# A change to a kernel

A Trainium2 kernel in raw Bass. Each change is traced through the code before it is run; then its result is given, and at the end why.

## The inputs

From the reference program:

~~~python
kernel_name = 'mk_perceiver_d1_seqx_r2_ca53b5'
~~~

The reference program's inputs, by name, type and shape:

~~~text
x: float32 [8, 64, 512]
ctx_1024: float32 [8, 1601, 512]
mask_BxS2_ik0: int32 [8, 1601]
L0_xattn_q_w: float32 [512, 512]
L0_xattn_q_b: float32 [512]
L0_xattn_k_w: float32 [512, 512]
L0_xattn_k_b: float32 [512]
L0_xattn_v_w: float32 [512, 512]
L0_xattn_v_b: float32 [512]
L0_attn_W_q: float32 [512, 512]
L0_ffn_gate_w: float32 [512, 8]
L0_ffn_gate_b: float32 [8]
L0_ffn_w1: float32 [8, 512, 2048]
L0_ffn_b1: float32 [8, 2048]
L0_ffn_w2: float32 [8, 2048, 512]
L0_ffn_b2: float32 [8, 512]
~~~

## The kernel

This version passes the check below. Parts that the changes do not touch are left out, as marked.

~~~python
from contextlib import ExitStack
import concourse.bass as bass
from concourse import mybir
ALU = mybir.AluOpType
ACT = mybir.ActivationFunctionType
AX = mybir.AxisListType
F32 = mybir.dt.float32
F32R = mybir.dt.float32r
BF16 = mybir.dt.bfloat16
I32 = mybir.dt.int32
U32 = mybir.dt.uint32
P = 128
BANK = 512
B, S, D = 8, 64, 512
LASTB = B - 1
T = B * S
TT = T // P
C = D // P
# ... lines 19 to 22 left out
KP = KT * P
KC = 400
NKC = 4
LKP = LK + LK % 2
CC = KP // NKC
# ... lines 28 to 30 left out
FC = 4
# ... lines 32 to 36 left out
HI, LO_TAIL, LO_MAIN = slice(0, SLOTS), slice(SLOTS, SLOTS + TAIL), slice(SLOTS + TAIL, 2 * SLOTS)
# ... lines 38 to 40 left out
B_HI, B_LO, B_HI2 = slice(0, E), slice(32, 32 + E), slice(64, 64 + E)
LOWEST = -3.0e38
def steps_of(last):
    steps = []
    for h in range(2):
        v = [("v", h, j) for j in range((KT + 1) // 2)]
        k = [] if h and last else [("k", 1 - h, j) for j in range(2 * NKC)]
# ... lines 48 to 70 left out
MINE = slice(0, EARLY * P)
# ... lines 72 to 76 left out
FIRST_K = 2 * NKC
FIRST_C, REST_C = slice(0, C // 2), slice(C // 2, C)
# ... lines 79 to 96 left out
def count(b, last, step):
    return NW * b + FIRST_K + ITEMS[last].index(step) + 1
def keys(k):
    return slice(KC * k, KC * (k + 1) if k < NKC - 1 else LKP)
def wide(bank, k):
    return bank[:, 0:keys(k).stop - KC * k]
# ... lines 103 to 111 left out
def before_bank(b, last, step):
# ... lines 113 to 116 left out
    return NW * b + FIRST_K + max(ITEMS[0].index(RING[0][other]) + 1 - NW, q - 3)
def pt_before(j):
    last = j - PTD if j >= PTD else max(m for m in range(NPT) if m % PTD == j) - NPT
    return last + 1 + PTD
def layer(nc, x, ctxT, mask, qwT, kwT, vwT, wqT, bias3, v_b, gate_w, gate_b, w1, b1, w2, b2, out):
    with ExitStack() as top:
        def sem(name):
            return top.enter_context(nc.semaphore(name))
        def sb(stack, name, shape, dt):
            return stack.enter_context(nc.sbuf_tensor(name, shape, dt))
        x_rows = nc.dram_tensor("x_rows", (E * CAP, D), F32).ap()
        y_rows = nc.dram_tensor("y_rows", (LASTE * SLOTS, D), F32).ap()
        x_by_expert = x_rows.rearrange("(e s) d -> e s d", e=E)
        y_by_expert = y_rows.rearrange("(e s) d -> e s d", e=LASTE)
        work = [top.enter_context(nc.psum_tensor(f"work{i}", [P, BANK], F32)) for i in range(4)]
        ptp = [top.enter_context(nc.psum_tensor(f"ptp{i}", [P, BANK], F32)) for i in range(3)]
        pv = top.enter_context(nc.psum_tensor("pv", [P, BANK], F32))
        ident = sb(top, "ident", [P, P], F32)
        ones = sb(top, "ones", [P, P], F32)
        qT = sb(top, "qT", [P, C, T], F32)
        biasT = sb(top, "biasT", [P, 3 * C], F32)
        stat = sb(top, "stat", [P, 64], F32)
        rsum = sb(top, "rsum", [P, B, 8], F32)
        rtok = sb(top, "rtok", [P, TT, 16], F32)
        xs = sb(top, "xs", [P, TT, D], F32)
        hn = sb(top, "hn", [P, TT, D], F32)
        with ExitStack() as m:
            kw = [sb(m, f"kw_{n}", [P, C, D], F32R) for n in ("hi", "lo")]
            vw = [sb(m, f"vw_{n}", [P, C, D], F32R) for n in ("hi", "lo")]
            cx = [sb(m, f"cx_{n}", [P, C, KP], F32R) for n in ("hi", "lo")]
            kk = [sb(m, f"kk_{n}", [P, 2, LKP], F32R) for n in ("hi", "lo")]
            pr = sb(m, "pr", [P, 4, KP], F32)
            negmask = sb(m, "negmask", [P, LKP], BF16)
            raw = sb(m, "raw", [P, 2, C, CC], F32)
            qbd = [sb(m, f"qbd_{n}", [P, 2, P], F32R) for n in ("hi", "lo")]
            folded = sb(m, "folded", [P, 2 * P], F32)
            summed = sb(m, "summed", [P, 2 * P], F32)
            smx = sb(m, "smx", [P, 8, NKC], F32)
            nmx = sb(m, "nmx", [P, 8], F32)
# ... lines 156 to 163 stand in the diff
                qwraw = sb(m2, "qwraw", [P, C, D], F32)
            qw_lo = sb(m, "qw_lo", [P, C, D], F32R)
            kwraw = sb(m, "kwraw", [P, C, D // 2], F32)
            brow = sb(m, "brow", [3 * C, P], F32)
        with ExitStack() as m:
            hT = sb(m, "hT", [P, C, T], F32)
            gT = sb(m, "gT", [P, C, T], F32)
            gw = sb(m, "gw", [P, C, E], F32)
            gb = sb(m, "gb", [P, TT, E], F32)
            b1r = sb(m, "b1r", [P, P], F32)
            b2raw = sb(m, "b2raw", [BK, D], F32)
            b2s = sb(m, "b2s", [BK, D], F32R)
            w1raw = sb(m, "w1raw", [P, 2, C, 512], F32)
            w2raw = sb(m, "w2raw", [P, 2, FC, D], F32)
            with ExitStack() as m2:
                y_out_rows = sb(m2, "y_out_rows", [P, ST, D], F32)
                y_low_rows = sb(m2, "y_low_rows", [P, D], F32)
            ys = [sb(m, f"y_{n}", [P, ST, D], F32R) for n in ("hi", "lo")]
# ... lines 182 to 190 left out
            before = sb(m, "before", [P, P], BF16)
# ... lines 192 to 202 left out
            xrow = sb(m, "xrow", [P, ST, D], F32)
# ... lines 204 to 215 left out
            with ExitStack() as m2:
                got_rows = sb(m2, "got_rows", [P, 2, TT, D], F32)
            xn = [sb(m, f"xn_{n}", [P, TT, D], F32R) for n in ("hi", "lo")]
            w1s = [sb(m, f"w1_{n}", [P, 2, C, 512], F32R) for n in ("hi", "lo")]
            hf = sb(m, "hf", [P, FC, SLOTS], F32)
            w2s = [sb(m, f"w2_{n}", [P, 2, FC, D], F32R) for n in ("hi", "lo")]
            with ExitStack() as m2:
                pre = sb(m2, "pre", [P, TT, P], F32)
# ... lines 224 to 227 left out
        wq2 = raw[:].rearrange("p a c n -> p (a c n)")[:, 0:C * D].rearrange("p (c n) -> p c n", c=C)
        vb = hn[:, TT - 1]
        qw = [qw_hi, qw_lo]
        vwraw = pr[:, 1:3, 0:D * C // 2].rearrange("p a (b n) -> p a b n", n=D)
        ld_x, ld_b = sem("x_loaded"), sem("biases_loaded")
        ld_qw, ld_vw = sem("q_weight_loaded"), sem("v_weight_loaded")
# ... lines 234 to 239 left out
        consts = sem("constants_ready")
# ... lines 241 to 244 left out
        t_full = sem("pre_psum_full")
        t_out = sem("pre_psum_drained")
        q_hi, q_lo = sem("q_weight_hi"), sem("q_weight_lo")
        xt_lo = sem("x_turned_lo")
        w_hi, w_lo = sem("weight_hi"), sem("weight_lo")
        c_hi, c_lo = sem("context_hi"), sem("context_lo")
# ... lines 251 to 253 left out
        kv_hi = sem("keys_values_hi")
        w_free = sem("work_bank_drained")
# ... lines 256 to 264 left out
        ld2 = [sem(f"late_load{i}") for i in range(6)]
# ... lines 266 to 292 left out
        yb = ptp + [pv]
        turn_banks = [work[1], work[2], yb[2], work[3]]
        def sum_bank(last, g):
            return work[3] if last and g == 3 else pv
        def scattered(ph, e):
            return 0 if ph == 0 else 1 + E * (ph - 1) + e
        last_banks = [yb[2], yb[3], work[0], work[1]]
# ... lines 300 to 311 left out
        def _(sp):
            def load_chunk(b, k, first=False):
                if not first:
                    own(sp, c_lo, NKC * b + k - 1)
                src = ctxT[b:b + 1] if isinstance(b, int) else ctxT[bass.ds(b, 1)]
                sp.dma_start(raw[:, k % 2], src[:, :, k * CC:(k + 1) * CC].rearrange(
                    "o (c p) n -> p (o c) n", p=P)).then_inc(ld_raw[k % 2], 16)
            def load_mask(b):
                src = mask[b:b + 1, :] if isinstance(b, int) else mask[bass.ds(b, 1), :]
                sp.dma_start(pr[:, 0, 0:LK].bitcast(I32), src.broadcast_to([P, LK])).then_inc(ld_mask, 16)
            sp.dma_start(brow[:], bias3).then_inc(ld_b, 16)
            def load_kw(h):
                cols = slice(h * D // 2, (h + 1) * D // 2)
                sp.wait_ge(kw0_lo, 1)
                sp.wait_ge(w_lo, 1)
                sp.dma_start(kwraw[:], kwT[:, cols].rearrange("(c p) n -> p c n", p=P)).then_inc(ld_kw[h], 16)
            for cs, kw_sem, c_sem in ((FIRST_C, ld_kw0, ld_c0), (REST_C, ld_kw[0], ld_raw[0])):
                rows = slice(cs.start * P, cs.stop * P)
                sp.dma_start(kwraw[:, cs], kwT[rows, 0:D // 2].rearrange("(c p) n -> p c n", p=P)
                             ).then_inc(kw_sem, 16)
# ... lines 332 to 338 stand in the diff
            for a in range(2):
                sp.dma_start(vwraw[:, a], vwT[a * D // 2:(a + 1) * D // 2, :].rearrange("(b p) n -> p b n", p=P)
# ... lines 341 to 347 stand in the diff
                sp.dma_start(x_by_expert[e, T:CAP], x[0:CAP - T]).then_inc(x_init, 16)
            for b in range(LASTB):
                for k in range(NKC):
                    load_chunk(b + 1, k)
                first_rows(b)
                own(sp, pt_full, NPT * b + 3 * TPH)
                load_mask(b + 1)
            first_rows(LASTE)
            sp.wait_ge(c_lo, NKC * B)
            sp.dma_start(wq2, wqT.rearrange("(c p) n -> p c n", p=P)).then_inc(ld2[1], 16)
            sp.wait_ge(w_free, count(LASTB, 1, ("v", 1, TPH - 1)))
            sp.dma_start(b1r[:], b1.rearrange("e (k j) -> (e k) j", j=P)).then_inc(ld2[4], 16)
            sp.dma_start(gw[:], gate_w.rearrange("(c p) n -> p c n", p=P)).then_inc(ld2[2], 16)
            sp.dma_start(gb[:], gate_b.broadcast_to([P, TT * E])).then_inc(ld2[3], 16)
            for i in range(BK // E):
                sp.dma_start(b2raw[i * E:(i + 1) * E, :], b2).then_inc(ld2[5], 16)
            def load_w1(ph, e, p, first=False):
                s, n = p % 2, e + E * ph
                if not first:
                    own(sp, w1_lo, NP * n + p - 1)
                src = w1[e:e + 1] if isinstance(e, int) else w1[bass.ds(e, 1)]
                sp.dma_start(w1raw[:, s], src[:, :, p * 512:(p + 1) * 512].rearrange(
                    "o (c p) n -> p (o c) n", p=P)).then_inc(ld_w1[s], 16)
            def load_w2(ph, e, p, first=False):
                s, n = p % 2, e + E * ph
                if not first:
                    own(sp, w2_lo, NP * n + p - 1)
                src = w2[e:e + 1] if isinstance(e, int) else w2[bass.ds(e, 1)]
                sp.dma_start(w2raw[:, s], src[:, p * 512:(p + 1) * 512, :].rearrange(
                    "o (c p) n -> p (o c) n", p=P)).then_inc(ld_w2[s], 16)
            def load_x(ph, e):
                n = e + E * ph
                own(sp, xg_full, 2 * n)
                src = x_by_expert[e:e + 1] if isinstance(e, int) else x_by_expert[bass.ds(e, 1)]
                low, mid, high = ph * SLOTS, ph * SLOTS + P, (ph + 1) * SLOTS
                sp.dma_start(xrow[:, 0], src[:, low:mid, :].rearrange("o p d -> p (o d)")).then_inc(ld_xr, 16)
                sp.dma_start(xrow[0:TAIL, 1], src[:, mid:high, :].rearrange("o p d -> p (o d)")).then_inc(ld_xr, 16)
            def expert(ph, e, fresh=False, last=False):
                for p in range(NP):
# ... lines 387 to 391 left out
                    if p == 1 and not last:
                        if fresh:
                            sp.wait_ge(x_sent, 16 * 2 * TT)
# ... lines 395 to 404 left out
            def crowded_experts(ph):
                experts(ph)
                if ph == BLOCKS - 1:
                    sp.wait_ge(y_out, TT * (scattered(ph, LASTE) + 2))
            overflow(sp, crowded_experts)
            for t in range(TT):
                sp.wait_ge(y_out, TT + t + 1)
                sp.dma_start(out[t * P:(t + 1) * P, :], xs[:, t]).then_inc(stored, 16)
            sp.wait_ge(stored, 16 * TT)
        @block.gpsimd
        def _(pool):
            pool.memset(ident[:], 0.0).then_inc(consts, 1)
            pool.memset(ones[:], 1.0).then_inc(consts, 1)
            pool.wait_ge(consts, 2)
            pool.affine_select(out=ident[:], in_=ident[:], compare_op=ALU.not_equal, fill=1.0, base=0,
                               pattern=[[-1, P]], channel_multiplier=1).then_inc(consts, 1)
            for q in qbd:
                pool.memset(q[:].bitcast(F32), 0.0).then_inc(consts, 1)
            pool.memset(pr[:, :, LKP:KP], 0.0).then_inc(consts, 1)
            pool.wait_ge(consts, 6)
            def ctx_lo(b, k):
                own(pool, c_hi, NKC * b + k + 1)
# ... lines 427 to 440 stand in the diff
            pool.sem_inc(att_over, 1)
            pool.wait_ge(att_over, 4)
            pool.memset(pre[:], 0.0).then_inc(zeroed, 1)
            pool.iota(iota_e[:], pattern=[[0, TT], [1, E]], base=0, channel_multiplier=0,
                      allow_small_or_imprecise_dtypes=True).then_inc(zeroed, 1)
            pool.iota(iota_s[:], pattern=[[1, SLOTS]], base=1, channel_multiplier=0,
                      allow_small_or_imprecise_dtypes=True).then_inc(zeroed, 1)
            pool.iota(slot_id[:], pattern=[[SLOTS, BLOCKS], [P, ST]], base=1, channel_multiplier=1,
                      allow_small_or_imprecise_dtypes=True).then_inc(zeroed, 1)
            pool.wait_ge(zeroed, 4)
            pool.tensor_scalar(slot_id[TAIL:P, :, 1], slot_id[TAIL:P, :, 1], -float(TAIL), None,
                               ALU.add).then_inc(zeroed, 1)
# ... lines 453 to 460 left out
            for t in range(EARLY):
                pool.wait_ge(x_hi, t + 1)
                pool.tensor_tensor(xn[1][:, t], hn[:, t], xn[0][:, t].bitcast(F32), ALU.subtract).then_inc(x_lo, 1)
            pool.wait_ge(rows_done, 1)
            pool.wait_ge(x_init, 16 * 2 * E)
            for k in range(2):
                for t in range(TT):
                    pool.indirect_dma_start(x_rows, bass.IndirectOffsetOnAxis(ap=row_i[:, k, t:t + 1], axis=0),
                                            hn[:, t], None).then_inc(x_sent, 16)
# ... lines 470 to 482 left out
        def _(act):
            def copy(dst, src, signal):
                act.activation(dst, src, ACT.Copy).then_inc(signal, 1)
            def ctx_hi(b, k):
                act.wait_ge(ld_raw[k % 2], 16 * (2 * b + k // 2 + 1))
                copy(cx[0][:, :, k * CC:(k + 1) * CC], raw[:, k % 2], c_hi)
            def root(o, ts):
                act.wait_ge(var_done, o)
                act.activation(stat[:, 44 + ts[0]:45 + ts[-1]], stat[:, 40 + ts[0]:41 + ts[-1]],
                               ACT.Sqrt).then_inc(root_done, 1)
            def key_hi(h, j, bank):
                k, m = j // 2, j % 2
                act.activation(kk[0][:, m, keys(k)], wide(work[bank], k), ACT.Identity,
                               bias=biasT[:, C + 2 * h + m:C + 2 * h + m + 1]).then_inc(kv_hi, 1)
            def kv_item(b, last, step):
# ... lines 498 to 502 left out
                else:
                    n = min(2, KT - 2 * j)
                    src = by_pair((ptp if spare(step) else work)[bank], n)
                    dst = value_parts(vv, j, n)[0]
                    act.activation(dst[0], src[0], ACT.Copy)
                    copy(dst[1], src[1], kv_hi)
            def first_keys(js):
                for j in js:
                    act.wait_ge(w_full, j + 1)
                    key_hi(0, j, j % 4)
            act.wait_ge(consts, 2)
            act.activation(stat[:, 60:61], ones[:, 0:1], ACT.Sqrt)
            act.wait_ge(t_full, 1)
            copy(biasT[:], pv[:, 0:3 * C], t_out)
            first = slice(0, D // 2)
            act.wait_ge(ld_kw0, 16)
            copy(kw[0][:, FIRST_C, first], kwraw[:, FIRST_C], kw0_hi)
            act.wait_ge(ld_c0, 16)
            copy(cx[0][:, FIRST_C, 0:CC], raw[:, 0, FIRST_C], c0_hi)
            act.wait_ge(ld_kw[0], 16)
            copy(kw[0][:, REST_C, first], kwraw[:, REST_C], w_hi)
            act.wait_ge(ld_raw[0], 16)
            copy(cx[0][:, REST_C, 0:CC], raw[:, 0, REST_C], c_hi)
            ctx_hi(0, 1)
            act.wait_ge(t_out, 1)
# ... lines 528 to 546 stand in the diff
                act.wait_ge(t_full, C + 2 + c)
                act.activation(qT[:, c], yb[c][:], ACT.Identity, bias=biasT[:, c:c + 1]).then_inc(q_done, 1)
                if c == 1:
                    act.wait_ge(ld_kw[1], 16)
                    copy(kw[0][:, :, D // 2:D], kwraw[:], w_hi)
            def exponentials(b, r):
                act.wait_ge(nmx_done, 8 * b + r + 1)
                row = pr[:, r % 4, 0:LKP]
                total = rsum[:, b, r:r + 1] if isinstance(b, int) else rsum[:, bass.ds(b, 1), r]
                act.activation(row, row, ACT.Exp, bias=nmx[:, r:r + 1], accum_out=total).then_inc(exp_done, 1)
            def pt_item(b, j):
# ... lines 558 to 560 left out
                copy(pt[:, j % PTD, 0:n, :, 0, :],
# ... lines 562 to 569 left out
            LAST_READ = {(CC * (k + 1) - 1) // (2 * P): k for k in range(NKC)}
            def body(b, last=False):
                for step in STEPS[last]:
# ... lines 573 to 575 left out
                    if kind == "v" and a == 1 and j in LAST_READ and not last:
                        ctx_hi(b + 1, LAST_READ[j])
# ... lines 578 to 590 left out
            act.activation(stat[:, 60:61], ones[:, 0:1], ACT.Sqrt)
            def w1_part(ph, e, p, fresh=False):
# ... lines 593 to 596 left out
                copy(w1s[0][:, s], w1raw[:, s], w1_hi)
            def w2_part(ph, e, p, fresh=False):
# ... lines 599 to 602 left out
                copy(w2s[0][:, s], w2raw[:, s], w2_hi)
            def turned(k, t, bank):
                act.wait_ge(m_full, filled(f"turn{k}_{t}"))
                copy(hT[:, :, t * P:(t + 1) * P], bank[:].rearrange("p (c n) -> p c n", c=C), m_out)
            def early_query(m_):
                act.wait_ge(m_full, filled(f"q0_{m_}"))
                copy(gT[:, m_, MINE], work[m_ - 1][:, MINE], m_out)
            def tokens_hi(t):
                act.wait_ge(ln2, TT + t + 1)
                copy(xn[0][:, t], hn[:, t], x_hi)
# ... lines 613 to 616 left out
            copy(b1T[:], pv[:, 0:P], m_out)
# ... lines 618 to 625 left out
            copy(gT[:, :, EARLY * P:T], work[3][:].rearrange("p (c n) -> p c n", c=C), m_out)
# ... lines 627 to 635 left out
            def gathered(n):
                for i in range(2):
                    act.wait_ge(xg_full, 2 * n + i + 1)
                    copy(xg[:, 2 * i:2 * i + 2, 0], yb[2 + i][:, 0:2 * SLOTS].rearrange("p (c n) -> p c n", c=2), xg_hi)
            def outputs(ph, e):
# ... lines 641 to 646 left out
                for i in range(ST):
                    copy(ys[0][:, i], yb[i][:], y_hi)
            def output_rows(e):
# ... lines 650 to 652 left out
                copy(y_low_rows[0:TAIL], yb[1][TAIL:P, :], y_low)
                copy(y_out_rows[:, 0], yb[0][:], y_main)
            def expert(ph, e, fresh=False, first=False, last=False):
                n = e + E * ph
                def low_part(p, f):
# ... lines 658 to 661 left out
                    col = 16 * e + FC * p + f
                    bias = b1T[:, col:col + 1] if isinstance(e, int) else b1T[:, bass.ds(col, 1)]
                    act.activation(hf[:, f], work[f][:, SLOTS:2 * SLOTS], ACT.Identity, bias=bias).then_inc(h_part, 1)
# ... lines 665 to 699 left out
            act.wait_ge(ld2[5], 16 * (BK // E))
            copy(b2s[:], b2raw[:], b2_hi)
# ... lines 702 to 704 left out
        def _(pe):
# ... lines 706 to 716 left out
            pe.wait_ge(consts, 3)
            pe.wait_ge(ld_b, 16)
            pe.transpose(pv[:, 0:3 * C], brow[:], ident[0:3 * C, 0:3 * C]).then_inc(t_full, 1)
            def key_item(b, h, j, bank):
                k, m = j // 2, j % 2
                if m == 0:
                    pe.wait_ge(c_lo, NKC * b + k + 1)
                products(wide(bank, k), lambda i, c: kw[i][:, c, (2 * h + m) * P:(2 * h + m + 1) * P],
                         lambda i, c: cx[i][:, c, keys(k)]).then_inc(w_full, 1)
            def value_item(h, j, bank):
                for n in range(min(2, KT - 2 * j)):
                    kt = 2 * j + n
                    last = products(bank[:, n * 2 * P:(n + 1) * 2 * P],
                                    lambda i, c: cx[i][:, c, kt * P:(kt + 1) * P],
                                    lambda i, c: vw[i][:, c, h * 2 * P:(h + 1) * 2 * P])
                last.then_inc(w_full, 1)
            def score_pair(b, last, a, k):
# ... lines 734 to 736 left out
                pe.wait_ge(w_free, before_bank(b, last, both[1]))
                for i, j in PASSES:
                    for rt in range(2):
                        rows = slice(2 * HD * rt, 2 * HD * (rt + 1))
                        ins = pe.matmul(wide(work[bank_of(last, both[rt])], k), qbd[i][rows, cc, :],
                                        kk[j][rows, cc, keys(k)], start=(i, j) == (0, 0), stop=(i, j) == (1, 0))
                        if (i, j) == (1, 0):
                            ins.then_inc(w_full, 1)
            def turn_rows_of(t, bank):
                for c in range(C):
                    last = pe.transpose(bank[:, c * P:(c + 1) * P], qT[:, c, t * P:(t + 1) * P], ident[:])
                return last
            def turn_tile(t, bank):
                for c in range(C):
                    last = pe.transpose(bank[:, c * P:(c + 1) * P], hn[:, t, c * P:(c + 1) * P], ident[:])
# ... lines 752 to 754 left out
            def item(b, last, step):
                kind, a, k = step
                bank = (ptp if spare(step) else work)[bank_of(last, step)]
# ... lines 758 to 761 left out
                if not spare(step):
                    pe.wait_ge(w_free, before_bank(b, last, step))
                elif k >= PTD:
                    pe.wait_ge(w_free, count(b, last, ("v", a, k - PTD)))
                if kind == "k":
                    key_item(b + 1 if a == 0 else b, a, k, bank)
# ... lines 768 to 775 left out
                elif kind == "q":
                    if k == 0:
                        pe.wait_ge(ld2[1], 16)
                        pe.wait_ge(w_free, count(b, last, ("n", 0, EARLY - 1)))
                    early_query(k, bank).then_inc(w_full, 1)
            READY = {(0, 0): ((kw0_hi, w_hi), (c0_hi, c_hi)), (0, 1): ((c0_lo, c_lo),), (1, 0): ((kw0_lo, w_lo),)}
            for i, j in PASSES:
                for half, cs in enumerate((FIRST_C, REST_C)):
                    for ready in READY[i, j]:
                        pe.wait_ge(ready[half], 1)
                    for m in range(2):
                        for c in range(cs.start, cs.stop):
                            first, final = c == 0 and (i, j) == PASSES[0], c == C - 1 and (i, j) == PASSES[-1]
                            last = pe.matmul(work[m][:, 0:KC], kw[i][:, c, m * P:(m + 1) * P], cx[j][:, c, 0:KC],
                                             start=first, stop=final)
                            if final:
# ... lines 792 to 804 stand in the diff
            pe.wait_ge(q_lo, 1)
            for m_ in range(C):
                products(yb[m_][:], lambda i, c: qw[i][:, c, m_ * P:(m_ + 1) * P],
                         lambda i, c: xnT[i][:, c]).then_inc(t_full, 1)
            pe.wait_ge(w_lo, 3)
            pe.sem_inc(pt_used, PTD)
            def turn(b, last, j):
                g, first = j // TPH, 2 * (j % TPH)
                pe.wait_ge(pt_lo, NPT * b + pt_before(j))
                if j % (2 * TPH) == 0:
                    pe.wait_ge(w_free, count(b, last, ("v", g // 2, TPH - 1)))
                if j % TPH == 0:
                    pe.wait_ge(exp_done, 8 * b + 2 * g + 2)
                for n in range(min(2, KT - first)):
                    for rt in range(2):
                        ins = pe.transpose(ptp[j % PTD][:, (2 * n + rt) * P:(2 * n + rt + 1) * P],
                                            pr[:, (2 * g + rt) % 4, (first + n) * P:(first + n + 1) * P], ident[:])
                ins.then_inc(pt_full, 1)
            def weigh(b, last, j):
# ... lines 824 to 828 left out
                elif first == 0:
                    pe.wait_ge(w_free, count(b, last, ITEMS[last][-1]))
# ... lines 831 to 860 left out
            def self_values(t, bank):
                pe.wait_ge(pre_done, 2 * (t + 1))
                pe.matmul(bank[:], pre[:, t], hn[:, t], start=True, stop=True).then_inc(m_full, 1)
            def logits(t):
                pe.wait_ge(m_out, copied(f"turn1_{t}"))
                bank = work[0] if t < EARLY else yb[1]
                return plain(bank[:, t * E:(t + 1) * E], lambda c: hT[:, c, t * P:(t + 1) * P], lambda c: gw[:, c])
            pe.wait_ge(w_free, count(LASTB, 1, ITEMS[1][-1]))
            early_query(1, work[0]).then_inc(m_full, 1)
# ... lines 870 to 872 left out
            pe.wait_ge(ld2[4], 16)
            pe.wait_ge(pv_free, 4 * B)
            pe.transpose(pv[:, 0:P], b1r[:], ident[:]).then_inc(m_full, 1)
            for m_ in range(2, C):
                early_query(m_, work[m_ - 1]).then_inc(m_full, 1)
# ... lines 878 to 880 left out
            for t in range(EARLY):
                self_scores(t, work[t])
# ... lines 883 to 886 left out
            for m_ in range(C):
                last = plain(work[3][:, m_ * P:(m_ + 1) * P], lambda c: wq2[:, c, m_ * P:(m_ + 1) * P],
# ... lines 889 to 896 left out
            pe.wait_ge(ld2[2], 16)
# ... lines 898 to 903 left out
            def earlier_tokens(ts, bank):
                for t in ts:
# ... lines 906 to 924 left out
            earlier_tokens(range(EARLY), work[1])
# ... lines 926 to 928 left out
            earlier_tokens(range(EARLY, TT), work[2])
# ... lines 930 to 935 left out
            def turn_tokens(n):
                pe.wait_ge(ld_xr, 32 * n)
                for st, rows in ((0, P), (1, TAIL)):
                    for c in range(C):
                        dst = yb[2 + c // 2][:, (c % 2) * SLOTS + st * P:(c % 2) * SLOTS + st * P + rows]
                        last = pe.transpose(dst, xrow[0:rows, st, c * P:(c + 1) * P], ident[0:rows, 0:rows])
# ... lines 942 to 970 left out
            def hidden(n, p, fresh=False):
# ... lines 972 to 975 left out
                for f in range(FC):
                    if not fresh:
                        pe.wait_ge(h_sum, FC * (NP * n + p) + f - 3)
                    for c in range(C):
                        pe.matmul(work[f][:, 0:2 * SLOTS], w1s[0][:, s, c, f * P:(f + 1) * P],
                                  xg[:, c].rearrange("p i n -> p (i n)"), start=c == 0, stop=False)
                        last = pe.matmul(work[f][:, 0:SLOTS], w1s[1][:, s, c, f * P:(f + 1) * P], xg[:, c, 0],
# ... lines 983 to 1003 left out
            def biases(ts):
                pe.wait_ge(cwT_done, 1)
                pe.wait_ge(b2_lo, 1)
                for t in ts:
# ... lines 1008 to 1010 left out
            def turn_rows():
                for t in range(TT):
                    last = pe.transpose(yb[2][0:E, t * P:(t + 1) * P], place[:, t, 0:E], ident[:])
                last.then_inc(m_full, 1)
                pe.wait_ge(cw_done, 3)
                for t in range(TT):
                    last = pe.transpose(yb[3][0:BK, t * P:(t + 1) * P], cw_k[:, t], ident[:])
# ... lines 1018 to 1059 left out
        def _(dve):
            steps = [0]
            def step(ins):
                ins.then_inc(chain, 1)
                steps[0] += 1
            def join():
                dve.wait_ge(chain, steps[0])
            st = stat[:, 0:24].rearrange("p (t s) -> p t s", t=TT)
            mv = stat[:, 24:32].rearrange("p (t s) -> p t s", t=TT)
            def statistics(src, ts):
# ... lines 1070 to 1081 stand in the diff
                            lambda: dve.tensor_tensor(z, z, v, ALU.mult),
                            lambda: dve.tensor_scalar(z, z, -0.5, 1.5, ALU.mult, ALU.add),
                            lambda: dve.tensor_tensor(y, y, z, ALU.mult)):
                    step(ins())
                    join()
            def normed(src, dst, signal, t):
                dve.tensor_scalar(dst[:, t], src[:, t], mv[:, t, 0:1], stat[:, 32 + t:33 + t],
                                  ALU.subtract, ALU.mult).then_inc(signal, 1)
            def layer_norm(src, dst, signal, o, ts=range(TT)):
                norm_weights(o, ts)
                for t in ts:
                    normed(src, dst, signal, t)
            def convert_mask(b):
# ... lines 1095 to 1100 stand in the diff
            step(dve.memset(negmask[:, LK:LKP], LOWEST))
            first = slice(0, D // 2)
            for cs, kw_ready, kw_done, c_ready, c_done in ((FIRST_C, kw0_hi, kw0_lo, c0_hi, c0_lo),
                                                           (REST_C, w_hi, w_lo, c_hi, c_lo)):
                dve.wait_ge(kw_ready, 1)
                dve.tensor_tensor(kw[1][:, cs, first], kwraw[:, cs], kw[0][:, cs, first].bitcast(F32),
                                  ALU.subtract).then_inc(kw_done, 1)
# ... lines 1108 to 1128 stand in the diff
                    cols = slice((a % 2) * S, (a % 2 + 1) * S)
                    tok = slice(b * S, (b + 1) * S) if isinstance(b, int) else bass.ds(b * S, S)
                    return qT[rows, 2 * h:2 * h + 2, tok], [q[rows, :, cols] for q in qbd]
                for a in range(HPC):
                    src, (hi, lo) = parts(a)
                    dve.tensor_copy(hi, src).then_inc(qbd_done, 1)
                own(dve, qbd_done, (2 * b + h) * 2 * HPC + HPC)
                for a in range(HPC):
                    src, (hi, lo) = parts(a)
                    dve.tensor_tensor(lo, src, hi.bitcast(F32), ALU.subtract).then_inc(qbd_done, 1)
            def row_weights(ts):
                bs = slice(2 * ts.start, 2 * ts.stop)
                dve.wait_ge(exp_done, 8 * bs.stop)
                for a in range(2):
                    for odd in range(2):
                        step(dve.tensor_copy(rtok[odd * S:(odd + 1) * S, ts.start:ts.stop, a:16:2],
                                             rsum[a * S:(a + 1) * S, bs.start + odd:bs.stop:2, :]))
                join()
                step(dve.reciprocal(rtok[:, ts.start:ts.stop], rtok[:, ts.start:ts.stop]))
                join()
            def scaled(t, bank):
                return dve.tensor_tensor(hn[:, t].rearrange("p (h d) -> p h d", d=HD),
                                         bank[:].rearrange("p (h d) -> p h d", d=HD),
                                         rtok[:, t].rearrange("p (h o) -> p h o", o=1).broadcast_to([P, 16, HD]), ALU.mult)
            def residual(t):
                step(dve.tensor_tensor(xs[:, t], xs[:, t], hn[:, t], ALU.add))
                join()
                statistics(xs, [t])
            def item(b, last, step):
                kind, a, k = step
                bank = (ptp if spare(step) else work)[bank_of(last, step)]
                if kind in "kv":
                    dve.wait_ge(kv_hi, NKV * b + FIRST_K + KV[last].index(step) + 1)
                if kind == "k":
                    key_lo(a, k, bank_of(last, step))
                elif kind == "v":
# ... lines 1165 to 1167 left out
                    dve.tensor_tensor(lo[0], src[0], hi[0].bitcast(F32), ALU.subtract)
                    dve.tensor_tensor(lo[1], src[1], hi[1].bitcast(F32), ALU.subtract).then_inc(w_free, 1)
                elif kind == "a":
                    dve.wait_ge(w_full, count(b, last, step))
                    scaled(k, bank).then_inc(w_free, 1)
                elif kind == "n":
                    dve.wait_ge(w_full, count(b, last, step))
                    dve.tensor_copy(hT[:, :, k * P:(k + 1) * P], bank[:].rearrange("p (c n) -> p c n", c=C)
                                    ).then_inc(w_free, 1)
                elif kind == "q":
                    dve.wait_ge(w_full, count(b, last, step))
                    dve.tensor_copy(gT[:, k, MINE], bank[:, MINE]).then_inc(w_free, 1)
                elif kind == "s":
                    own(dve, w_full, count(b, last, step))
                    sl = keys(k)
                    dve.tensor_tensor_reduce(pr[:, a % 4, sl], wide(bank, k), negmask[:, sl], SCALE, LOWEST,
                                             ALU.add, ALU.max, smx[:, a, k:k + 1]).then_inc(w_free, 1)
                    if k == NKC - 1:
                        dve.wait_ge(w_free, count(b, last, step))
# ... lines 1187 to 1191 left out
            def pt_item(b, j):
                dve.wait_ge(pt_hi, NPT * b + j + 1)
                n = min(2, KT - 2 * (j % TPH))
                dve.tensor_tensor(pt[:, j % PTD, 0:n, :, 1, :],
                                  ptp[j % PTD][:, 0:n * 2 * P].rearrange("p (n r d) -> p n r d", n=n, r=2),
                                  pt[:, j % PTD, 0:n, :, 0, :].bitcast(F32), ALU.subtract).then_inc(pt_lo, 1)
            def group_out(b, last, g):
                own(dve, folded_done, 4 * b + g + 1)
                sums = sum_bank(last, g)
                for rt in range(2):
                    rows = slice(2 * HD * rt, 2 * HD * (rt + 1))
                    ins = dve.tensor_tensor(summed[rows], sums[rows, rt * 2 * P:(rt + 1) * 2 * P], folded[rows], ALU.add)
                ins.then_inc(pv_free, 1)
                dve.wait_ge(pv_free, 4 * b + g + 2)
                for a in range(HPC):
                    rows, cols = slice(HD * a, HD * (a + 1)), slice(S * (a % 2), S * (a % 2 + 1))
                    low = slice(P + S * (a % 2), P + S * (a % 2 + 1))
                    tok = slice(b * S, (b + 1) * S) if isinstance(b, int) else bass.ds(b * S, S)
                    ins = dve.tensor_tensor(qT[rows, g, tok], summed[rows, cols], summed[rows, low], ALU.add)
                ins.then_inc(att_rows, 1)
            def body(b, last=False):
                for step in STEPS[last]:
# ... lines 1214 to 1223 left out
                    if kind == "r":
                        dve.wait_ge(w_free, count(b, last, ("a", 0, j)))
                        dve.wait_ge(vb_done, TT)
                        residual(j)
                    if kind == "l":
                        norm_weights(2, range(EARLY))
                    if kind == "m":
                        normed(xs, hn, ln2, j)
                    if kind == "q":
                        row_weights(range(EARLY, TT))
                    if kind in "vskanq":
                        item(b, last, step)
                    if step == ("s", 3, NKC - 1):
                        query_blocks(b, 1)
                    if step == ("s", 7, NKC - 1) and not last:
# ... lines 1239 to 1254 stand in the diff
            query_blocks(0, 0)
            weight_lo(3, [w[:, :, D // 2:D] for w in kw], kwraw[:])
            convert_mask(0)
            dve.wait_ge(q_done, C)
            dve.sem_inc(pt_lo, PTD)
            dve.sem_inc(pv_free, 1)
            dve.wait_ge(mask_done, 1)
            for b in range(LASTB):
                body(b)
                dve.wait_ge(mask_done, b + 2)
# ... lines 1265 to 1270 left out
            layer_norm(xs, hn, ln2, 3, range(EARLY, TT))
            def w1_part(n, p):
                s = p % 2
                dve.wait_ge(w1_hi, NP * n + p + 1)
                dve.tensor_tensor(w1s[1][:, s], w1raw[:, s], w1s[0][:, s].bitcast(F32),
                                  ALU.subtract).then_inc(w1_lo, 1)
            def w2_part(n, p):
                s = p % 2
                dve.wait_ge(w2_hi, NP * n + p + 1)
                dve.tensor_tensor(w2s[1][:, s], w2raw[:, s], w2s[0][:, s].bitcast(F32),
                                  ALU.subtract).then_inc(w2_lo, 1)
            def add(t, bank):
                dve.wait_ge(m_full, filled(f"own{t}"))
                step(dve.tensor_tensor(xs[:, t], xs[:, t], bank[:], ALU.add))
                join()
                statistics(xs, [t])
            def blocks(t, bank):
                dve.wait_ge(m_full, filled(f"pre{t}"))
                for a in range(2):
                    r = slice(S * a, S * (a + 1))
# ... lines 1291 to 1293 left out
            for t in range(EARLY):
                blocks(t, work[t])
            add(0, yb[0])
            add(1, yb[3])
            add(2, yb[2])
            layer_norm(xs, hn, ln2, 4, range(EARLY))
            blocks(EARLY, yb[1])
            add(EARLY, yb[1])
            layer_norm(xs, hn, ln2, 5, range(EARLY, TT))
            def choose(ts, bank, name):
                r = slice(ts[0], ts[-1] + 1)
                dve.wait_ge(m_full, filled(name))
                step(dve.tensor_tensor(logit[:, r], bank[:, ts[0] * E:(ts[-1] + 1) * E].rearrange("p (t e) -> p t e", e=E),
                                       gb[:, r], ALU.add))
                join()
                for t in ts:
                    step(dve.max(top8[:, t], logit[:, t]))
                join()
                for t in ts:
# ... lines 1313 to 1316 left out
                for k in range(2):
                    step(dve.tensor_tensor(best[:, k, r], iota_e[:, r], idxf[:, r, k:k + 1].broadcast_to([P, len(ts), E]),
                                           ALU.is_equal))
                join()
                dve.tensor_tensor(chosen[:, r], best[:, 0, r], best[:, 1, r], ALU.add).then_inc(chosen_done, 1)
            def picks(ts, bank, name, done):
                r = slice(ts[0], ts[-1] + 1)
                dve.wait_ge(m_full, filled(name))
                dve.wait_ge(chosen_done, done)
                dve.scalar_tensor_tensor(out=place[:, r, 0:E],
                                         in0=bank[:, ts[0] * E:(ts[-1] + 1) * E].rearrange("p (t e) -> p t e", e=E),
                                         scalar=1.0, in1=chosen[:, r], op0=ALU.add, op1=ALU.mult).then_inc(place_done, 1)
                dve.wait_ge(place_done, done)
                for t in ts:
                    dve.tensor_scalar(pick[:, t], iota_s[:], place[:, t, 0:1], None, ALU.is_equal).then_inc(pick_done, 1)
            dve.wait_ge(ld2[3], 16)
            choose(range(EARLY), work[0], "logits0")
            dve.wait_ge(x_hi, TT)
            dve.tensor_tensor(xn[1][:, EARLY], hn[:, EARLY], xn[0][:, EARLY].bitcast(F32), ALU.subtract).then_inc(last_x_lo, 1)
            picks(range(EARLY), work[1], "earlier0", 1)
            choose(range(EARLY, TT), yb[1], "logits1")
            dve.tensor_tensor(wts[:, 0], top8[:, :, 1], top8[:, :, 0], ALU.subtract).then_inc(gate_diff, 1)
            picks(range(EARLY, TT), work[2], "earlier1", 2)
            dve.tensor_copy(ones_e[:], ones[0:E, :]).then_inc(placeT_done, 1)
            def gathered(n):
                for i in range(2):
                    dve.wait_ge(xg_hi, 2 * n + i + 1)
                    dve.tensor_tensor(xg[:, 2 * i:2 * i + 2, 1], yb[2 + i][:, 0:2 * SLOTS].rearrange("p (c n) -> p c n", c=2),
                                      xg[:, 2 * i:2 * i + 2, 0].bitcast(F32), ALU.subtract).then_inc(xg_lo, 1)
            def row(e):
                mine = ident[0:E, e:e + 1] if isinstance(e, int) else ident[0:E, bass.ds(e, 1)]
# ... lines 1348 to 1353 left out
            def output_rows(e):
                dve.wait_ge(y_low, e + 1)
                dve.tensor_tensor(y_out_rows[0:TAIL, 1], yb[1][0:TAIL, :], y_low_rows[0:TAIL], ALU.add).then_inc(y_sum, 1)
            def add_rows():
                dve.wait_ge(wk_done, 1)
                dve.wait_ge(got, 16 * 2 * TT)
                for k in range(2):
                    for t in range(TT):
                        step(dve.scalar_tensor_tensor(out=xs[:, t], in0=got_rows[:, k, t], scalar=wk[:, k, t:t + 1],
                                                      in1=xs[:, t], op0=ALU.mult, op1=ALU.add))
                    join()
            def outputs(o):
                for i in range(ST):
                    dve.wait_ge(y_hi, ST * o + i + 1)
                    dve.tensor_tensor(ys[1][:, i], yb[i][:], ys[0][:, i].bitcast(F32), ALU.subtract).then_inc(y_lo, 1)
            def add_outputs(o, e):
                dve.wait_ge(y_out, TT * (o + 1))
                for t in range(TT):
                    dve.wait_ge(y_put, TT * o + t + 1)
                    col = cw[:, t, e:e + 1] if isinstance(e, int) else cw[:, t, bass.ds(e, 1)]
                    src = last_banks[t] if isinstance(o, int) and o == 0 else yb[2 + t % 2]
                    dve.scalar_tensor_tensor(out=xs[:, t], in0=src[:], scalar=col, in1=xs[:, t],
                                             op0=ALU.mult, op1=ALU.add).then_inc(y_out, 1)
            def biases(ts):
                for t in ts:
                    dve.wait_ge(m_full, filled(f"b2_{t}"))
                    dve.tensor_tensor(xs[:, t], xs[:, t], yb[2 + t % 2][:], ALU.add).then_inc(y_out, 1)
            def places_and_weights():
# ... lines 1382 to 1386 left out
                dve.tensor_tensor(b2s[B_HI2], b2raw[B_HI2], b2s[B_HI2].bitcast(F32), ALU.subtract).then_inc(b2_lo, 1)
                chosen_e = idxf[:, :, 0:2].rearrange("p t k -> p k t")
                step(dve.scalar_tensor_tensor(out=slot_f[:], in0=chosen_e, scalar=-float(CAP), in1=row_f[:],
                                              op0=ALU.mult, op1=ALU.add))
# ... lines 1391 to 1401 left out
            def expert(ph, e, fresh=False, first=False, last=False):
                n = e + E * ph
                def summed_up(p, f):
                    dve.wait_ge(h_part, FC * (NP * n + p) + f + 1)
                    dve.tensor_tensor(hf[:, f], work[f][:, 0:SLOTS], hf[:, f], ALU.add).then_inc(h_sum, 1)
# ... lines 1407 to 1491 left out
            dve.tensor_tensor(cw_k[:, :, B_LO], cw[:], cw_hi[:].bitcast(F32), ALU.subtract).then_inc(cw_done, 1)
# ... lines 1493 to 1520 left out
~~~

## The check

Each version is built for the chip and then run in the instruction-level simulator with its race detector on. The run must end, and the outputs must be finite and agree with the reference within bounds. A version can fail by a data race, a semaphore race, a deadlock, NaN or inf, wrong values, a read of memory that it has not written, or a refusal by the build. The simulator fills memory that was never written with NaN and refuses most reads of bytes that still belong to an earlier tile.

## Change 1, to the kernel above

~~~diff
--- before.py
+++ after.py
@@ -156,8 +156,6 @@
             with ExitStack() as m2:
                 vv = sb(m2, "vv", [P, KT, 2, 2, 2, 2 * HD], F32R)
                 pt = sb(m2, "pt", [P, PTD, 2, 2, 2, P], F32R)
-            with ExitStack() as m2:
-                xin = sb(m2, "xin", [P, TT, D], F32)
             qw_hi = sb(m, "qw_hi", [P, C, D], F32R)
             xnT = [sb(m, f"xnT_{n}", [P, C, T], F32R) for n in ("hi", "lo")]
             with ExitStack() as m2:
@@ -332,7 +330,7 @@
                 sp.dma_start(raw[:, 0, cs], ctxT[0:1, rows, 0:CC].rearrange("o (c p) n -> p (o c) n", p=P)
                              ).then_inc(c_sem, 16)
             load_chunk(0, 1, True)
-            sp.dma_start(xin[:], x.rearrange("(t p) d -> p t d", p=P)).then_inc(ld_x, 16)
+            sp.dma_start(xs[:], x.rearrange("(t p) d -> p t d", p=P)).then_inc(ld_x, 16)
             load_chunk(0, 2)
             load_chunk(0, 3)
             sp.dma_start(qwraw[:], qwT.rearrange("(c p) n -> p c n", p=P)).then_inc(ld_qw, 16)
@@ -341,7 +339,7 @@
                              ).then_inc(ld_vw, 16)
             load_kw(1)
             load_mask(0)
-            sp.dma_start(xs[:], x.rearrange("(t p) d -> p t d", p=P)).then_inc(ld2[0], 16)
+            sp.wait_ge(t_full, C + 1)
             sp.dma_start(vb, v_b.broadcast_to([P, D])).then_inc(ld2[0], 16)
             def first_rows(e):
                 sp.dma_start(x_by_expert[e, 0:T], x).then_inc(x_init, 16)
@@ -427,14 +425,13 @@
                 sl = slice(k * CC, (k + 1) * CC)
                 pool.tensor_tensor(cx[1][:, :, sl], raw[:, k % 2], cx[0][:, :, sl].bitcast(F32),
                                    ALU.subtract).then_inc(c_lo, 1)
-            pool.wait_ge(c_lo, 2)
-            for k in range(2, NKC):
-                ctx_lo(0, k)
+            pool.wait_ge(c_lo, NKC)
             for b in range(1, B):
                 for k in range(NKC):
                     ctx_lo(b, k)
                 if b == B // 2:
-                    pool.wait_ge(ld2[0], 32)
+                    pool.wait_ge(ld2[0], 16)
+                    pool.wait_ge(ld_x, 16)
                     for t in range(TT):
                         pool.tensor_tensor(xs[:, t], xs[:, t], vb, ALU.add).then_inc(vb_done, 1)
             pool.wait_ge(c_lo, NKC * B)
@@ -528,19 +525,19 @@
             first_keys(range(0, 2))
             ctx_hi(0, 2)
             root(1, range(TT))
+            first_keys(range(2, 4))
+            ctx_hi(0, 3)
             act.wait_ge(ln_scale, 1)
             for t in range(TT):
-                act.activation(xin[:, t], xin[:, t], ACT.Identity, bias=stat[:, 52 + t:53 + t],
+                act.activation(hn[:, t], xs[:, t], ACT.Identity, bias=stat[:, 52 + t:53 + t],
                                scale=stat[:, 32 + t:33 + t]).then_inc(ln1, 1)
-            first_keys(range(2, 3))
-            ctx_hi(0, 3)
-            first_keys(range(3, 4))
+            first_keys(range(4, 6))
+            act.wait_ge(ld_qw, 16)
+            copy(qw_hi[:], qwraw[:], q_hi)
             for c in range(C):
                 act.wait_ge(t_full, c + 2)
                 copy(xnT[0][:, c], yb[c][:], t_out)
-            act.wait_ge(ld_qw, 16)
-            copy(qw_hi[:], qwraw[:], q_hi)
-            first_keys(range(4, FIRST_K))
+            first_keys(range(6, FIRST_K))
             act.wait_ge(ld_vw, 32)
             copy(vw[0][:].rearrange("p (a b) n -> p a b n", a=2), vwraw, w_hi)
             for c in range(C):
@@ -792,13 +789,16 @@
                                 last.then_inc(w_full, 1)
             for j in range(2, 4):
                 key_item(0, 0, j, work[j])
+            for j in range(4, 6):
+                pe.wait_ge(w_free, j - 3)
+                key_item(0, 0, j, work[j % 4])
             pe.wait_ge(ln1, TT)
             pe.wait_ge(t_out, 1)
             for c in range(C):
                 for t in range(TT):
-                    last = pe.transpose(yb[c][:, t * P:(t + 1) * P], xin[:, t, c * P:(c + 1) * P], ident[:])
+                    last = pe.transpose(yb[c][:, t * P:(t + 1) * P], hn[:, t, c * P:(c + 1) * P], ident[:])
                 last.then_inc(t_full, 1)
-            for j in range(4, FIRST_K):
+            for j in range(6, FIRST_K):
                 pe.wait_ge(w_free, j - 3)
                 key_item(0, 0, j, work[j % 4])
             pe.wait_ge(xt_lo, C)
@@ -1070,12 +1070,16 @@
                 for t in ts:
                     step(dve.bn_stats(st[:, t], src[:, t]))
                 join()
-            def norm_weights(o, ts):
+            def norm_weights(o, ts, meanwhile=()):
                 for t in ts:
                     step(dve.bn_aggr(mv[:, t], st[:, t]))
                 join()
                 v, root, y, z = (stat[:, c + ts[0]:c + 1 + ts[-1]] for c in (40, 44, 32, 48))
                 dve.tensor_scalar(v, mv[:, ts[0]:ts[-1] + 1, 1], EPS, None, ALU.add).then_inc(var_done, 1)
+                for j in meanwhile:
+                    first_key(j)
+                if meanwhile:
+                    first_ctx_lo(2)
                 dve.wait_ge(root_done, o)
                 for ins in (lambda: dve.reciprocal(y, root),
                             lambda: dve.tensor_tensor(z, y, y, ALU.mult),
@@ -1095,6 +1099,13 @@
                 dve.wait_ge(ld_mask, 16 * (b + 1))
                 dve.tensor_scalar(negmask[:, 0:LK], pr[:, 0, 0:LK].bitcast(I32), 0.0, LOWEST,
                                   ALU.is_gt, ALU.mult).then_inc(mask_done, 1)
+            def key_lo(h, j, bank):
+                k, m = j // 2, j % 2
+                sl = keys(k)
+                col = C + 2 * h + m
+                dve.scalar_tensor_tensor(out=kk[1][:, m, sl], in0=wide(work[bank], k),
+                                         scalar=biasT[:, col:col + 1], in1=kk[0][:, m, sl].bitcast(F32),
+                                         op0=ALU.add, op1=ALU.subtract).then_inc(w_free, 1)
             def weight_lo(i, w, whole):
                 dve.wait_ge(w_hi, i)
                 dve.tensor_tensor(w[1], whole, w[0].bitcast(F32), ALU.subtract).then_inc(w_lo, 1)
@@ -1108,21 +1119,20 @@
                 dve.wait_ge(c_ready, 1)
                 dve.tensor_tensor(cx[1][:, cs, 0:CC], raw[:, 0, cs], cx[0][:, cs, 0:CC].bitcast(F32),
                                   ALU.subtract).then_inc(c_done, 1)
-            dve.wait_ge(c_hi, 2)
-            dve.tensor_tensor(cx[1][:, :, CC:2 * CC], raw[:, 1], cx[0][:, :, CC:2 * CC].bitcast(F32),
-                              ALU.subtract).then_inc(c_lo, 1)
+            def first_ctx_lo(k):
+                dve.wait_ge(c_hi, k + 1)
+                sl = slice(k * CC, (k + 1) * CC)
+                dve.tensor_tensor(cx[1][:, :, sl], raw[:, k % 2], cx[0][:, :, sl].bitcast(F32),
+                                  ALU.subtract).then_inc(c_lo, 1)
+            def first_key(j):
+                dve.wait_ge(kv_hi, j + 1)
+                key_lo(0, j, j % 4)
+            first_ctx_lo(1)
             dve.wait_ge(ld_x, 16)
-            statistics(xin, range(TT))
-            norm_weights(1, range(TT))
+            statistics(xs, range(TT))
+            norm_weights(1, range(TT), (0, 1))
             dve.scalar_tensor_tensor(out=stat[:, 52:52 + TT], in0=mv[:, :, 0], scalar=-1.0, in1=stat[:, 32:32 + TT],
                                      op0=ALU.mult, op1=ALU.mult).then_inc(ln_scale, 1)
-            def key_lo(h, j, bank):
-                k, m = j // 2, j % 2
-                sl = keys(k)
-                col = C + 2 * h + m
-                dve.scalar_tensor_tensor(out=kk[1][:, m, sl], in0=wide(work[bank], k),
-                                         scalar=biasT[:, col:col + 1], in1=kk[0][:, m, sl].bitcast(F32),
-                                         op0=ALU.add, op1=ALU.subtract).then_inc(w_free, 1)
             def query_blocks(b, h):
                 def parts(a):
                     rows = slice(HD * a, HD * (a + 1))
@@ -1239,16 +1249,18 @@
                         query_blocks(b + 1, 0)
                 if not last:
                     convert_mask(b + 1)
-            for j in range(FIRST_K):
-                if j == 4:
-                    for c in range(C):
-                        dve.wait_ge(t_out, c + 2)
-                        dve.tensor_tensor(xnT[1][:, c], yb[c][:], xnT[0][:, c].bitcast(F32), ALU.subtract).then_inc(xt_lo, 1)
-                if j == 6:
-                    dve.wait_ge(q_hi, 1)
-                    dve.tensor_tensor(qw_lo[:], qwraw[:], qw_hi[:].bitcast(F32), ALU.subtract).then_inc(q_lo, 1)
-                dve.wait_ge(kv_hi, j + 1)
-                key_lo(0, j, j % 4)
+            for j in range(2, 4):
+                first_key(j)
+            first_ctx_lo(3)
+            for j in range(4, 6):
+                first_key(j)
+            dve.wait_ge(q_hi, 1)
+            dve.tensor_tensor(qw_lo[:], qwraw[:], qw_hi[:].bitcast(F32), ALU.subtract).then_inc(q_lo, 1)
+            for c in range(C):
+                dve.wait_ge(t_out, c + 2)
+                dve.tensor_tensor(xnT[1][:, c], yb[c][:], xnT[0][:, c].bitcast(F32), ALU.subtract).then_inc(xt_lo, 1)
+            for j in range(6, FIRST_K):
+                first_key(j)
             weight_lo(2, [w[:].rearrange("p (a b) n -> p a b n", a=2) for w in vw], vwraw)
             dve.wait_ge(consts, 5)
             dve.wait_ge(q_done, 2)
~~~

### Trace

1. The diff in order.
   - The SBUF tensor `xin` goes.
   - SP loads x into `xs` on `ld_x`. The later `xs` load is replaced by `sp.wait_ge(t_full, C + 1)`, ahead of the `vb` load (`hn[:, TT-1]`).
   - Pool drops `ctx_lo(0, 2..3)`, waits `c_lo >= NKC`, and then waits `ld2[0] >= 16` and `ld_x >= 16`.
   - ACT is reordered: keys 2,3 and `ctx_hi(0, 3)` come first, then normalisation from `xs` into `hn`, keys 4,5, `qw_hi`, the `xnT` copies, and keys 6,7.
   - PE does keys 4,5 before the transposes, which now read `hn`.
   - DVE's `norm_weights` gains `meanwhile`. `key_lo` moves up, `first_ctx_lo` and `first_key` are new, and the key loop is unrolled.

2. Space and aliasing. `xin` sat in a closed `m2`, so its 4*512*4 = 8192 bytes began where `qw_hi` (8192 bytes) begins. Removing it moves no other tensor. Does the earlier `copy(qw_hi[:], qwraw[:], q_hi)` now hit live bytes? The other tensors at that offset are `vv` and `pt`, which are first written by value items. PE reaches those after `pe.wait_ge(q_lo, 1)` and the q products, so the bytes are free. `qw_lo` lies exactly over `qwraw`. DVE's in-place subtract waits `q_hi >= 1`, which ACT raises after its read.

3. Who writes `xs` and `hn` before the first read? `statistics(xs, ...)` follows `dve.wait_ge(ld_x, 16)`. ACT reads `xs` after `ln_scale`, which DVE raises after that wait, so the load is ordered ahead of it. ACT writes `hn[:, t]` with `ln1`, and PE waits `ln1 >= 4` before transposing `hn`. Shapes and dtype F32 match the old `xin`.

4. Can the v_b DMA overwrite `hn[:, 3]` too early? `t_full` gets 1 from the `brow` transpose, then one per c from `last.then_inc(t_full, 1)`: 2, 3, 4, 5. The q products raise it later, to 6..9. `C + 1` = 5 is therefore the last `hn` transpose. The Trainium skill's TensorE page states that matmuls complete in program order, so all sixteen reads are over. ACT's writes ended before `ln1` = 4. This one is ordered.

5. Pool's in-place add on `xs` at b = 4. `ld2[0]` now has one load, so 16 is its full count, and `ld_x >= 16` covers x. ACT's and DVE's reads of `xs` must precede the add. The chain is DVE stats, `var_done`, `root_done`, `ln_scale`, ACT, `ln1`, PE, `t_full` 5, SP, vb load, `ld2[0]`, Pool. Every link is a printed wait. The later `residual` still waits `vb_done >= TT`.

6. `c_lo` now has DVE as its first writer for counts 1..4: the REST_C part, then `first_ctx_lo(1)`, `(2)` and `(3)`. Could Pool's increments meet a wait meant for DVE's? Pool waits `c_lo >= 4` before `ctx_lo(1, 0)`, so its first increment makes 5. SP's `load_chunk(0, 2)` needs 1, `(0, 3)` needs 2, `(1, 0)` needs 3 and `(1, 1)` needs 4. Each is the count after DVE has read the chunk in the same `raw` slot. ACT's read is ordered too, because each `first_ctx_lo(k)` waits `c_hi >= k + 1`.

7. Is there a cycle among ACT, DVE, PE and SP?
   - DVE: `first_ctx_lo(1)` needs `c_hi` 2, from `ctx_hi(0, 1)`, which precedes any key wait. It then raises `var_done` and waits `kv_hi` 1 and 2.
   - ACT: `first_keys(range(0, 2))` needs only PE's first products. `ctx_hi(0, 2)` needs `ld_raw[0]` = 32, from SP after `c_lo` 1.
   - DVE `first_ctx_lo(2)` needs `c_hi` 3, which ACT has raised by then. ACT `root(1, ...)` needs `var_done` 1, already raised. DVE then gets `root_done` and raises `ln_scale`.
   - ACT keys 2,3 need PE's `key_item` with `c_lo >= 2`, already met. `ctx_hi(0, 3)` needs `ld_raw[1]` = 32, loaded after `c_lo` 2.
   - PE keys 4,5 need `c_lo >= 3` and `w_free >= 1, 2`, which are DVE's keys 0 and 1 and `first_ctx_lo(2)`. All of these come before `root_done` on DVE and need nothing from keys 4,5.

   No cycle appears up to here.

8. The second part. ACT normalises, giving `ln1` 4. PE transposes after keys 4,5. ACT keys 4,5 wait `w_full` 5 and 6. DVE does keys 2,3, `first_ctx_lo(3)` (`c_hi` 4), keys 4,5, then waits `q_hi`. ACT raises `q_hi` after `ld_qw`; SP issued that load after `load_chunk(0, 3)`. The `xnT` copies wait `t_full` 2..5 and DVE waits `t_out` 2..5. PE keys 6,7 wait `c_lo >= 4` and `w_free >= 3, 4`, which are keys 2 and 3. ACT takes keys 6,7 after its copies. All of this proceeds.

9. PSUM banks. Keys 4,5 reuse `work[0]` and `work[1]`. `w_free` 1 and 2 come from DVE's `key_lo` of keys 0 and 1, which itself followed ACT's `kv_hi`, so both readers are done. Keys 6,7 on `work[2]` and `work[3]` wait 3 and 4. The transposes use `yb[0..3]`: `pv` is free through `t_out >= 1` and the `ptp` banks are fresh. DVE reads `yb[c]` only after ACT's `t_out`, and the q products wait `xt_lo >= C`. No two engines share a bank at once.

10. Do the inserted DVE items harm `norm_weights`? `v` in `stat[:, 40..43]` is not touched by `key_lo`, which writes `kk[1]`, or by `first_ctx_lo`, which writes `cx[1]`. `y` still follows `root_done`, and the joins count only `step` increments, so `chain` values agree. `biasT` was written by ACT before `kv_hi`. Later `norm_weights` calls pass an empty `meanwhile`. `first_key` and `first_ctx_lo` are defined before the first call at `norm_weights(1, ...)`.

11. SP now stalls on `t_full` 5 before `first_rows` and the batch loop. Nothing up to the fifth `t_full` needs a later SP load: chunks 0..3, qw, vw, kw(1) and the mask are already issued. `load_kw(1)` waits `kw0_lo` and `w_lo` 1, both raised at DVE's start.

12. Weighing. The riskiest new access is the v_b DMA into `hn[:, 3]`, which now holds the normalised x. `sp.wait_ge(t_full, C + 1)` closes it. Users of `ld2[0]` or `xin` in lines left out cannot be checked. The printed lines show no fault, and the forecast is that the version runs through and agrees with the reference.

Verdict before the run: it passes the check (chance of passing: 88 in 100).

### Result

The version failed with a data race.

~~~text
RaceCondition: Single-core race (core 0)
READ(pr) without proper synchronization with prior op WRITE(pr) which is Pool instruction #11, but this READ is only synchronized with Pool instructions through #10.
Prior Instruction I-607 :  PL Memset out=[dt.float32@pr_set+1602:[[6656, 128], [1664, 4], [1, 62]]] mode=Const constant=0  update:S[constants_ready]++1
Current Instruction I-4625 :  PE Matmult wait:S[probabilities_lo]>=7 out=[dt.float32@ptp0_set:[[512, 128], [1, 128]]] in=[dt.float32@ident_set:[[128, 128], [1, 128]], dt.float32@pr_set+1536:[[6656, 128], [1, 128]]] start_tensor_calc=True stop_tensor_calc=True is_transpose=True tile_size=(128, 128) tile_position=(0, 0) 
~~~

## Trying a fix

The PE transpose (I-4625) reads `pr_set+1536` for 128 columns, up to `KP` = 1664. Its last 62 columns, from `LKP` = 1602, were written only by `pool.memset(pr[:, :, LKP:KP], 0.0)` (I-607), the sixth increment of `constants_ready`. PE waits only `consts >= 3`; DVE waits `consts >= 5` before the query blocks, which fits cover through Pool #10 but not #11. Before the change, Pool's `ctx_lo(0, 2)`, behind `consts >= 6`, raised `c_lo` to 3, and PE's key wait on it carried the memset along. Replacing `pool.wait_ge(c_lo, 2)` and its loop gave counts 3 and 4 to DVE, so Pool first raises `c_lo` to 5, too late for batch 0's first turns. PE must learn of increment six before its first turn that reads columns from `LKP` on. A direct wait there keeps the early products unheld, unlike raising the initial wait; the other printed engines skip these columns.

~~~diff
--- before.py
+++ after.py
@@ -808,4 +808,5 @@
                          lambda i, c: xnT[i][:, c]).then_inc(t_full, 1)
             pe.wait_ge(w_lo, 3)
+            pe.wait_ge(consts, 6)
             pe.sem_inc(pt_used, PTD)
             def turn(b, last, j):
~~~

`consts` receives exactly six printed increments, the last from the `pr` memset, so PE's new wait orders every later turn behind it. Pool reaches that memset after waiting only on its own constants, so no cycle can form. No data, count or space changes. The remaining risk is another order that Pool's dropped `c_lo` increments carried in a left-out line, or a race that this message hid; the printed lines show none. Chance of passing: 89 in 100.

The patched version passed the check.

The run confirms that the sixth `consts` increment was the missing order and that no further fault lay behind it in the simulator; the patched version was not run on a chip. `pe.wait_ge(consts, 6)` cures the fault: the transposes now follow the memset by a wait of their own. It adds one wait on PE and gives up no part of the change. No other printed place needs mending.

## Why change 1 failed

The deciding rule, on the architecture page of the Trainium skill, is that engines run in parallel and synchronise only through semaphores. PE's order after another engine's write is therefore only what its waits carry, directly or through a chain.

On a chip no printed wait would order the failing transpose after the memset either; the failing version was not run on one.

The trace in hindsight. Step 6 stopped short. It showed of Pool that "its first increment makes 5" and asked only whether counts could be confused and whether `raw` slots were safe. It assumed that moving the increments of `c_lo` from Pool to DVE lost nothing else. Step 1 listed "Pool drops `ctx_lo(0, 2..3)`", yet no step asked what Pool work lay before those increments. A search of the printed waits on `consts` outside Pool, 3 on PE, 2 on ACT and 5 on DVE, would have shown that none reached the sixth.

Step 12's riskiest access, the `vb` load, was not the fault, and its "The printed lines show no fault" was wrong. Step 2 also says value items first write `pt`; `pt_item` does, and `pt` lies behind `vv`, past the 8192 bytes of `qw_hi`, not at that offset. Step 7 says that ACT has raised `c_hi` 3 "by then" and that `var_done` 1 is "already raised"; no wait makes either certain at that point, and it is DVE's wait on `c_hi` and ACT's wait on `var_done` that cover them.

To carry over. When a change moves a semaphore's increments from one engine to another, list the old engine's earlier writes that waiters on that semaphore received in order for free. For each one that a waiter, or an engine ordered behind it, still relies on, find another wait or chain of waits that covers it.
